# A change to a kernel

A Trainium2 kernel in raw Bass. Each change is traced through the code before it is run; then its result is given, and at the end why.

## The inputs

From the reference program:

~~~python
kernel_name = 'mk_flamingo_gated_d1_seqx_r2_d109e3'
~~~

The reference program's inputs, by name, type and shape:

~~~text
x: float32 [8, 512, 2048]
ctx_4096: float32 [8, 512, 2048]
mask_Bx1x4096_ff1: float32 [8, 1, 2048]
g_xattn: float32 [1]
g_ffn: float32 [1]
L0_xattn_Wq: float32 [256, 512]
L0_xattn_bq: float32 [256]
L0_xattn_Wk: float32 [256, 512]
L0_xattn_bk: float32 [256]
L0_xattn_Wv: float32 [256, 512]
L0_xattn_bv: float32 [256]
L0_xattn_Wo: float32 [512, 256]
L0_xattn_bo: float32 [512]
L0_ffn_W_res: float32 [16, 2048]
L0_ffn_W_pre: float32 [4, 2048]
L0_ffn_W_post: float32 [4, 2048]
L0_ffn_H_res_base: float32 [4, 4]
L0_ffn_H_pre_base: float32 [4]
L0_ffn_H_post_base: float32 [4]
L0_ffn_gate: float32 [1]
L0_ffn_W_branch: float32 [512, 512]
~~~

## The kernel

This version passes the check below. Parts that the changes do not touch are left out, as marked.

~~~python
from contextlib import ExitStack
import concourse.bass as bass
from concourse import mybir
F32 = mybir.dt.float32
BF16 = mybir.dt.bfloat16
ALU = mybir.AluOpType
ACT = mybir.ActivationFunctionType
AX = mybir.AxisListType
P = 128
B, D, S = 8, 512, 2048
W = 128
HEADS, DH = 8, 32
E = HEADS * DH
DT = D // P
ET = E // P
HPT = P // DH
CH = 4 * W
NC = S // CH
WPC = CH // W
UPC = WPC * ET
UNITS = NC * UPC
NG = B * NC
NU = B * UNITS
SCALE = float(DH) ** -0.5
NEG = -float(2 ** 40)
LN_EPS = 1e-5
RMS_EPS = 1.1920929e-07
N = 4
C = S // N
NL = 32
ITERS = 50
TAU = 0.1
SEG = 10
LG = 4
ROWS = 3 * DH
STACKED = 16 * (6 * HPT + 1)
SC = S // P
RETURNS = range(SEG, ITERS, SEG)
SMALL = 10 + 3 * len(RETURNS)
FIRST, LAST = -2 * UPC, NU + UNITS + 8
T_AT = 6
STAT_AT = 8
SELECT_AT = 11
SINK_AT = 12
SINK_PER_STEP = 3
XPRE_AT = [26, 28, 30, 32]
OUT_AT = [29, 31, 33, 35]
XS_AT = 3
XS = DT * 4
def ffn_step(g):
    f = (g - T_AT) // UNITS - 1
    return f, g - UNITS * (f + 1)
def chunk_step(g):
    return g // UPC, g % UPC
def project_at(g):
    G, r = chunk_step(g)
    made = []
    if 0 <= G + 1 < NG:
        made += {0: [("q", G + 1, 0)], 1: [("q", G + 1, 1)], 2: [("k", G + 1, 0)], 3: [("k", G + 1, 1)],
                 6: [("v", G + 1, 0)], 7: [("v", G + 1, 1)]}.get(r, [])
    if 0 <= G - 1 < NG and r in (4, 5):
        made += [("o", G - 1, 2 * (r - 4)), ("o", G - 1, 2 * (r - 4) + 1)]
    return made
def banked_at(g):
    made = project_at(g)
    if g == -1:
        made.append(("csum", 0, 0))
    f, e = ffn_step(g)
    if 0 <= f < B:
        if T_AT <= e < T_AT + SC // LG:
            made += [("t", f, LG * (e - T_AT) + j) for j in range(LG)]
        if e == SELECT_AT:
            made.append(("sel", f, 0))
        if e - 1 in XPRE_AT:
            made.append(("pre", f, XPRE_AT.index(e - 1)))
    return made
BANKED = [x for g in range(FIRST, LAST) for x in banked_at(g)]
PLACE = {x: n for n, x in enumerate(BANKED)}
ORDINAL = {}
_seen = {}
# ... lines 81 to 83 left out
def bcast(ap, axis, n):
    ap = ap.unsqueeze(axis)
    shape = list(ap.shape)
    shape[axis] = n
    return ap.broadcast_to(shape)
class Chain:
    def __init__(self, eng, sem):
        self.eng, self.sem, self.n = eng, sem, 0
    def link(self, ins):
        self.n += 1
        ins.then_inc(self.sem, 1)
        self.eng.wait_ge(self.sem, self.n)
def program(nc, x, ctx4, mask_bc, mask_t, gates, wq_t, bq, wk_t, bk, wv_t, bv, wo_t, bo, wf_t, base,
            w_branch, ident, stack_i, eye4, out):
    with ExitStack() as ctx:
        def sb(name, shape, dt=F32):
            return ctx.enter_context(nc.sbuf_tensor(name, shape, dt))
        def ps(name):
            return ctx.enter_context(nc.psum_tensor(name, [P, 512], F32))
        def sem(name):
            return ctx.enter_context(nc.semaphore(name))
# ... lines 105 to 165 left out
        pre = sb("pre", [P, DT, N])
        post = sb("post", [P, DT, N])
        ffw = sb("ffw", [P, LG + 2, 512])
        otile = ffw[:, 0:N, :]
# ... lines 170 to 176 left out
        f1 = ps("f1")
        def bank(what):
            return pool_ps[PLACE[what] % 3]
# ... lines 180 to 227 left out
        x1_added = [sem(f"x1_added{i}") for i in range(2)]
        bias_ready = sem("bias_ready")
        lg_full = sem("lg_full")
        lg_copied = sem("lg_copied")
        small_req = sem("small_req")
        small_done = sem("small_done")
        xp_first = sem("xp_first")
        xpre_ready = sem("xpre_ready")
        y_full = sem("y_full")
        coef_ready = sem("coef_ready")
        acc_ready = sem("acc_ready")
        out_ready = sem("out_ready")
        out_stored = [sem(f"out_stored{i}") for i in range(2)]
        dve_setup = sem("dve_setup")
        dve_att = sem("dve_att")
        dve_ffn = sem("dve_ffn")
        xr = x.rearrange("b (t p) s -> b p t s", p=P)
        cr = ctx4.rearrange("b (t p) s -> b p t s", p=P)
        outr = out.rearrange("b (t p) s -> b t p s", p=P)
        SMALL_LOADS = [(bq_sb[:], bq), (bk_sb[:], bk), (bv_sb[:], bv), (bo_sb[:], bo), (base_sb[:], base),
                       (id_sb[:], ident), (sti[:], stack_i), (eye_sb[:], eye4), (gate_sb[:], gates)]
        block = ctx.enter_context(nc.Block())
        def cols(G):
            return slice(G % NC * CH, (G % NC + 1) * CH)
        def o_part(G, et, m):
            both = o_sb[:, G % 2, et, :].bitcast(BF16)
            return both[:, m * CH:(m + 1) * CH]
        def place(k):
            G, r = divmod(k, UPC)
            return G, r // ET, r % ET
        def sink_steps(e):
            its = [1 + SINK_PER_STEP * (e - SINK_AT) + part for part in range(SINK_PER_STEP)]
            return [it if e >= SINK_AT and it < ITERS else None for it in its]
        @block.sync
        def _(sp):
            def load_xc(G):
                sp.dma_start(xc[:], xr[G // NC, :, :, cols(G)]).then_inc(xc_loaded, 16)
            def load_ctx(G):
                sp.dma_start(ctx_raw[:], cr[G // NC, :, :, cols(G)]).then_inc(ctx_loaded, 16)
            def load_mask(G):
                sp.dma_start(maskbc[:, G % NC, :], mask_bc[G // NC:G // NC + 1, cols(G)].broadcast_to([P, CH])
                             ).then_inc(mask_loaded[G % NC], 16)
            def load_maskt(b):
                sp.dma_start(maskt[:, b % 2, :], mask_t[b]).then_inc(maskt_loaded[b % 2], 16)
            def load_xs(b, p):
                q = XS * (b - 1) + p
                if q >= 2:
                    sp.wait_ge(xs_taken, q - 1)
                t, j = divmod(p, 4)
                sp.dma_start(xs[:, q % 2, :], xr[b, :, t, j * 512:(j + 1) * 512]).then_inc(xs_loaded[q % 2], 16)
            def stack(G, dst, blocks):
                for r, (src, part) in enumerate(blocks):
                    for h in range(HPT):
                        sp.dma_start(dst[r * DH:(r + 1) * DH, G % 2, :, h, :],
                                     src[h * DH:(h + 1) * DH, part, :, :]).then_inc(stack_loaded[G % 2], 16)
            def load_w(i, src, loaded):
                sp.dma_start(w_raw[i].rearrange("p (t e) -> p t e", t=src.shape[0] // P),
                             src.rearrange("(t p) e -> p t e", p=P)).then_inc(loaded, 16)
            def load_x0(t):
                sp.dma_start(x1[1][:, t, :], xr[0, :, t, :]).then_inc(x0_loaded[t], 16)
# ... lines 288 to 295 left out
            load_xc(0)
            for G in range(NC - 1):
                load_mask(G)
            load_maskt(0)
# ... lines 300 to 304 left out
            sp.dma_start(wb[:], w_branch.rearrange("(t p) e -> p t e", p=P)).then_inc(ffn_loaded, 16)
            for g in range(FIRST, NU):
                G, r = chunk_step(g)
                b, u = divmod(g, UNITS)
                if r == 0 and 1 <= G + 2 < NG:
                    sp.wait_ge(x_split, DT * (G + 2))
                    load_xc(G + 2)
                if g >= 0 and u < XS and b + 1 < B:
                    load_xs(b + 1, u)
                if r == 2 and 0 <= G + 1 < NG:
                    sp.wait_ge(qk_ready, 4 * (G + 1) + 2)
                    stack(G + 1, q_st, ((q_hl, 0), (q_hl, 1), (q_hl, 0)))
                if r == 4 and 0 <= G + 1 < NG:
                    sp.wait_ge(qk_ready, 4 * (G + 1) + 4)
                    stack(G + 1, k_st, ((k_hl, 0), (k_hl, 0), (k_hl, 1)))
                    sp.wait_ge(negrow_ready, G + 2)
                    sp.dma_start(k_st[ROWS:ROWS + 1, (G + 1) % 2].rearrange("p t h j -> p (t h) j"),
                                 bcast(neg_row[:], 1, HEADS)).then_inc(stack_loaded[(G + 1) % 2], 16)
                if r == 5 and 1 <= G + 2 < NG:
                    sp.wait_ge(ctx_split, G + 2)
                    load_ctx(G + 2)
                if r == 6 and NC <= G + 4 and G + 3 < NG:
                    if G > 0:
                        sp.wait_ge(wo_read, DT * G)
                    load_mask(G + 3)
                if u == UPC + 6 and g >= 0 and b + 2 < B:
                    sp.wait_ge(bias_ready, b + 1)
                    load_maskt(b + 2)
        @block.gpsimd
        def _(pool):
            def norm_x(G, t):
                if t == 0:
                    pool.wait_ge(xc_loaded, 16 * (G + 1))
                    pool.wait_ge(xstat_ready, G // NC + 1)
                nc.gpsimd.tensor_scalar(xc[:, t, :], xc[:, t, :], ra[:, 2, t:t + 1], ra[:, 4, t:t + 1],
                                        ALU.mult, ALU.add).then_inc(x_norm, 1)
            def split_x(G, t):
                pool.wait_ge(x_norm, DT * G + t + 1)
                pool.wait_ge(x_hi, DT * G + t + 1)
                nc.gpsimd.tensor_tensor(x_hl[:, 1, t, :], xc[:, t, :], x_hl[:, 0, t, :], ALU.subtract
                                        ).then_inc(x_split, 1)
            def split_ctx(G, t):
                pool.wait_ge(ctx_hi, DT * G + t + 1)
                ins = nc.gpsimd.tensor_tensor(ctx_hl[:, 1, t, :], ctx_raw[:, t, :], ctx_hl[:, 0, t, :], ALU.subtract)
                if t == DT - 1:
                    ins.then_inc(ctx_split, 1)
            def add_x(G, h):
                pool.wait_ge(wo_read, DT * G + 2 * h + 2)
                if G:
                    pool.wait_ge(x1_added[h], 16 * G)
                b = G // NC
                pool.dma_start(x1[b % 2][:, 2 * h:2 * h + 2, cols(G)], xr[b, :, 2 * h:2 * h + 2, cols(G)],
                               accum_op=ALU.add).then_inc(x1_added[h], 16)
            def store(f, t, pair):
                pool.wait_ge(out_ready, f * (2 * DT) + 2 * t + pair + 1)
                half = slice(2 * pair * C, 2 * (pair + 1) * C)
                pool.dma_start(outr[f, t, :, half], otile[:, 2 * pair:2 * pair + 2, :].rearrange("p n c -> p (n c)")
                               ).then_inc(out_stored[pair], 16)
            pool.memset(q_st[ROWS:ROWS + 1], 1.0).then_inc(zeroed, 1)
            pool.wait_ge(zeroed, 1)
            for g in range(FIRST, LAST):
                G, r = chunk_step(g)
                if 0 <= G + 2 < NG and r >= 4:
                    split_x(G + 2, r - 4)
                if 0 <= G + 2 < NG and 3 <= r < 3 + DT:
                    norm_x(G + 2, r - 3)
                if 0 <= G + 1 < NG and 1 <= r <= DT:
                    split_ctx(G + 1, r - 1)
                if 0 <= G - 1 < NG and r in (5, 6):
                    add_x(G - 1, r - 5)
                f, e = ffn_step(g)
                if 0 <= f < B:
                    for t in range(DT):
                        for pair in range(2):
                            if e == OUT_AT[t] + pair:
                                store(f, t, pair)
            for pair in range(2):
                pool.wait_ge(out_stored[pair], 16 * DT * B)
        @block.tensor
        def _(pe):
            PARTS = ((0, 0), (0, 1), (1, 0))
            def bank_free(what):
                n = PLACE[what]
                if n < 3:
                    return
                kind, c, i = BANKED[n - 3]
                if kind == "q":
                    pe.wait_ge(qk_ready, 4 * c + i + 1)
                elif kind == "k":
                    pe.wait_ge(qk_ready, 4 * c + 2 + i + 1)
                elif kind == "v":
                    pe.wait_ge(v_ready, 2 * c + i + 1)
                elif kind == "o":
                    pe.wait_ge(wo_read, DT * c + i + 1)
                elif kind == "t":
                    pe.wait_ge(t_copied, SC * c + i + 1)
                elif kind == "sel":
                    pe.wait_ge(sel_read, c + 1)
                elif kind == "pre":
                    pe.wait_ge(xt_copied, DT * c + i + 1)
                else:
                    pe.wait_ge(csum_read, 1)
            def project_x(what):
                kind, G, i = what
                w = {"q": wq, "k": wk}[kind]
                if i == 0 and kind == "q":
                    pe.wait_ge(x_split, DT * (G + 1))
                if G == 0 and i == 0:
                    pe.wait_ge(w_split, 1 if kind == "q" else 2)
                for t in range(DT):
                    for a, m in PARTS:
                        ins = nc.tensor.matmul(bank(what)[:], w[:, a, t, i * P:(i + 1) * P], x_hl[:, m, t, :],
                                               start=(t == 0 and a + m == 0), stop=(t == DT - 1 and a == 1))
                ins.then_inc(bank_full, 1)
# ... lines 419 to 432 left out
            def output(what):
                kind, G, t = what
                if t == 0:
                    pe.wait_ge(gelu_done, ET * (G + 1))
                if t == 0 and G == 0:
                    pe.wait_ge(w_split, 4)
                for et in range(ET):
                    for a, m in PARTS:
                        ins = nc.tensor.matmul(bank(what)[:], wo[:, a, et, t * P:(t + 1) * P], o_part(G, et, m),
                                               start=(et == 0 and a + m == 0), stop=(et == ET - 1 and a == 1))
                ins.then_inc(bank_full, 1)
            def sum_w(what):
                pe.wait_ge(ffn_loaded, 32)
                pe.wait_ge(consts_ready, 1)
                for k in range(SC):
                    ins = nc.tensor.matmul(bank(what)[:, 0:NL], ones[:], wf[:, k, :], start=(k == 0),
                                           stop=(k == SC - 1))
                ins.then_inc(bank_full, 1)
            def transpose_x(what):
                kind, f, k = what
                if k % LG == 0:
                    for h in range(2):
                        pe.wait_ge(x1_added[h], 16 * (NC * f + k // LG + 1))
                if f == 0 and k == 0:
                    pe.wait_ge(small_loaded, 16 * len(SMALL_LOADS))
                for t in range(DT):
                    ins = nc.tensor.transpose(bank(what)[:, t * P:(t + 1) * P], x1[f % 2][:, t, k * P:(k + 1) * P],
                                              id_sb[:])
                ins.then_inc(bank_full, 1)
            def select(what):
                kind, f, i = what
                pe.wait_ge(lg_copied, f + 1)
                for t in range(DT):
                    ins = nc.tensor.matmul(bank(what)[:, t * NL:(t + 1) * NL], lgs[:, t * P:(t + 1) * P], sti[:],
                                           start=True, stop=True)
                ins.then_inc(bank_full, 1)
            def transpose_pre(what):
                kind, f, t = what
                pe.wait_ge(xpre_ready, DT * f + t + 1)
                for j in range(C // P):
                    ins = nc.tensor.transpose(bank(what)[:, j * P:(j + 1) * P], xpre[:, j * P:(j + 1) * P], id_sb[:])
                ins.then_inc(bank_full, 1)
# ... lines 475 to 510 left out
                                     probs[:, k % 2, h * W:(h + 1) * W], start=True, stop=True)
                for h in range(HPT):
                    rows = slice(h * DH, (h + 1) * DH)
                    ins = nc.tensor.matmul(av_ps[rows, W:2 * W], ones[:, 0:DH],
                                           probs[:, k % 2, h * W:(h + 1) * W], start=True, stop=True)
                ins.then_inc(av_full, 1)
            def logits(f, n):
                pe.wait_ge(t_copied, SC * f + LG * (n + 1))
                if f and n == 0:
                    pe.wait_ge(out_ready, f * (2 * DT))
                for j in range(LG):
                    ins = nc.tensor.matmul(f1[j * NL:(j + 1) * NL, :], wf[:, LG * n + j, :], ffw[:, j, :],
                                           start=(n == 0), stop=(n == SC // LG - 1))
                ins.then_inc(lg_full, 1)
            def branch(f, t):
                pe.wait_ge(xt_copied, DT * f + t + 1)
                if t:
                    pe.wait_ge(out_ready, f * (2 * DT) + 2 * t)
                for j in range(C // P):
                    ins = nc.tensor.matmul(f1[:], xpt[:, j * P:(j + 1) * P], wb[:, j, :],
                                           start=(j == 0), stop=(j == C // P - 1))
                ins.then_inc(y_full, 1)
            for g in range(FIRST, LAST):
                if 0 <= g < NU:
                    scores(g)
                if 0 <= g - 1 < NU:
                    scores_t(g - 1)
                if 0 <= g - 2 < NU:
                    values(g - 2)
                f, e = ffn_step(g)
                if 0 <= f < B:
                    if T_AT < e <= T_AT + SC // LG:
                        logits(f, e - T_AT - 1)
                    if e in OUT_AT:
                        branch(f, OUT_AT.index(e))
                for what in banked_at(g):
                    bank_free(what)
                    if what[0] in "qk":
                        project_x(what)
                    elif what[0] == "v":
                        project_ctx(what)
                    elif what[0] == "o":
                        output(what)
                    elif what[0] == "t":
                        transpose_x(what)
                    elif what[0] == "sel":
                        select(what)
                    elif what[0] == "pre":
                        transpose_pre(what)
                    else:
                        sum_w(what)
        @block.scalar
        def _(act):
            def hi_ctx(G, t):
                if t == 0:
                    act.wait_ge(ctx_loaded, 16 * (G + 1))
                    if G:
                        act.wait_ge(bank_full, PLACE["v", G - 1, 1] + 1)
                nc.scalar.activation(ctx_hl[:, 0, t, :], ctx_raw[:, t, :], ACT.Copy).then_inc(ctx_hi, 1)
            def hi_x(G, t):
                act.wait_ge(x_norm, DT * G + t + 1)
                if t == 0 and G:
                    act.wait_ge(bank_full, PLACE["k", G - 1, 1] + 1)
                nc.scalar.activation(x_hl[:, 0, t, :], xc[:, t, :], ACT.Copy).then_inc(x_hi, 1)
            def xstat(b):
                act.wait_ge(var_ready, b + 1)
                nc.scalar.activation(ra[:, 1, :], ra[:, 0, :], ACT.Ln).then_inc(rs_act, 1)
                act.wait_ge(rs_act, 2 * b + 1)
                nc.scalar.activation(ra[:, 3, :], ra[:, 1, :], ACT.Exp, scale=-0.5).then_inc(rs_act, 1)
            def read_qk(what):
                kind, G, i = what
                act.wait_ge(bank_full, PLACE[what] + 1)
                if i == 0 and kind == "q" and G:
                    act.wait_ge(stack_loaded[(G - 1) % 2], STACKED * ((G - 1) // 2 + 1))
                dst, bias = {"q": (q_hl, bq_sb), "k": (k_hl, bk_sb)}[kind]
                nc.scalar.activation(dst[:, 0, i, :], bank(what)[:], ACT.Identity, bias=bias[:, i:i + 1]
                                     ).then_inc(qk_hi, 1)
            def read_v(what):
                kind, G, i = what
                act.wait_ge(bank_full, PLACE[what] + 1)
                if i == 0 and G >= 2:
                    act.wait_ge(av_full, UPC * (G - 1))
                nc.scalar.activation(v_t[:, G % 2, 2 * i:2 * i + 2, :].rearrange("p w e -> p (w e)"), bank(what)[:],
                                     ACT.Copy).then_inc(v_ready, 1)
            def exp_scores(k):
                b, w = divmod(k // ET, S // W)
                if k % UNITS == 0:
                    act.wait_ge(bias_ready, b + 1)
                act.wait_ge(st_full, k + 1)
                if k >= 2:
                    act.wait_ge(av_full, k - 1)
                nc.scalar.activation(probs[:, k % 2, :], st_ps[k % 2][:], ACT.Exp,
                                     bias=key_bias[:, b % 2, w:w + 1], scale=SCALE).then_inc(exp_done, 1)
            def inverse_den(k):
                act.wait_ge(av_full, k + 1)
                if k >= 2:
                    act.wait_ge(o_done, k - 1)
                nc.scalar.activation(lnden[:, k % 2, :], av_ps[:, W:2 * W], ACT.Ln).then_inc(ln_done, 1)
                act.wait_ge(ln_done, k + 1)
                nc.scalar.activation(rden[:, k % 2, :], lnden[:, k % 2, :], ACT.Exp, scale=-1.0
                                     ).then_inc(rden_done, 1)
            def gelu(G):
                nc.scalar.preload_act_table_set("gelu_and_others")
                act.wait_ge(o_done, UPC * (G + 1))
                for et in range(ET):
                    if G:
                        act.wait_ge(gelu_done, ET * (G - 1) + et + 1)
                    nc.scalar.activation(g_sb[:, et, :], o_sb[:, G % 2, et, :], ACT.Gelu,
                                         bias=bv_sb[:, et:et + 1]).then_inc(gelu_hi, 1)
                    act.wait_ge(gelu_hi, 2 * (ET * G + et) + 1)
                    nc.scalar.activation(o_part(G, et, 0), g_sb[:, et, :], ACT.Copy).then_inc(gelu_hi, 1)
                nc.scalar.preload_act_table_set("natural_log_exp_and_others")
            def copy_t(what):
                kind, f, k = what
                act.wait_ge(bank_full, PLACE[what] + 1)
                if k < LG and f:
                    for pair in range(2):
                        act.wait_ge(out_stored[pair], 16 * DT * f)
                if k >= LG and k % LG == 0:
                    act.wait_ge(lg_full, SC // LG * f + k // LG)
                nc.scalar.activation(ffw[:, k % LG, :], bank(what)[:], ACT.Copy).then_inc(t_copied, 1)
            def copy_lg(f):
                act.wait_ge(lg_full, SC // LG * (f + 1))
                nc.scalar.activation(lgs, f1[:], ACT.Copy).then_inc(lg_copied, 1)
            exp_k = (ke[:], zl[:], ACT.Exp, 1.0)
            ln_sum = (sln[:], ssum[:], ACT.Ln, 1.0)
# ... lines 637 to 643 left out
            def answer(f, start, n):
                for i in range(start, start + n):
                    dst, src, func, scale = asked[i]
                    act.wait_ge(small_req, SMALL * f + i + 1)
                    nc.scalar.activation(dst, src, func, scale=scale).then_inc(small_done, 1)
            def first_products(f, t):
                if t == 0:
                    act.wait_ge(coef_ready, 2 * f + 1)
                else:
                    act.wait_ge(bank_full, PLACE["pre", f, t - 1] + 1)
                nc.scalar.activation(xpre, x1[f % 2][:, t, 0:C], ACT.Identity, bias=rb[:, 6, t:t + 1],
                                     scale=pre[:, t, 0:1]).then_inc(xp_first, 1)
            def copy_pre(what):
                kind, f, t = what
                act.wait_ge(bank_full, PLACE[what] + 1)
                if t:
                    act.wait_ge(y_full, DT * f + t)
                nc.scalar.activation(xpt, bank(what)[:], ACT.Copy).then_inc(xt_copied, 1)
            def first_out(f, t, pair):
                if t == 0 and pair == 0:
                    act.wait_ge(coef_ready, 2 * f + 2)
                if t:
                    act.wait_ge(out_stored[pair], 16 * (DT * f + t))
                for i in range(2 * pair, 2 * pair + 2):
                    nc.scalar.activation(otile[:, i, :], x1[f % 2][:, t, 0:C], ACT.Identity, bias=ccon[:, t, i:i + 1],
                                         scale=cmat[:, t, i, 0:1]).then_inc(acc_ready, 1)
            def w_parts(i, dst, loaded):
                if i < 3:
                    act.wait_ge(loaded, 16)
                else:
                    act.wait_ge(wo_scaled, 1)
                nc.scalar.activation(dst[:, 0].rearrange("p t e -> p (t e)"), w_raw[i], ACT.Copy).then_inc(w_hi, 1)
# ... lines 676 to 683 left out
            for g in range(FIRST, LAST):
                G, r = chunk_step(g)
                b, u = divmod(g, UNITS)
                f, e = ffn_step(g)
                banked = banked_at(g)
                if 0 <= g - 1 < NU:
                    exp_scores(g - 1)
                if 0 <= g - 2 < NU:
                    inverse_den(g - 2)
                for what in banked:
                    if what[0] in "qk":
                        read_qk(what)
                    elif what[0] == "v":
                        read_v(what)
                if 0 <= G + 1 < NG and r < DT:
                    hi_ctx(G + 1, r)
                if 0 <= G + 2 < NG and r >= 4:
                    hi_x(G + 2, r - 4)
                if g == FIRST + UPC + 3:
                    w_parts(2, wv, wv_loaded)
                if g == -2:
                    w_parts(3, wo, wo_loaded)
                if 0 <= G - 1 < NG and r == 2:
                    gelu(G - 1)
                if g >= 0 and u == XS + 2 and b + 1 < B:
                    xstat(b + 1)
                if 0 <= f < B:
                    for what in banked:
                        if what[0] == "t":
                            copy_t(what)
                        elif what[0] == "pre":
                            copy_pre(what)
                    if e == T_AT + SC // LG:
                        copy_lg(f)
                    if e == STAT_AT:
                        answer(f, 0, 4)
                    if e == SELECT_AT:
                        answer(f, 4, 6)
                    for n, it in enumerate(RETURNS):
                        if it in sink_steps(e):
                            answer(f, 10 + 3 * n, 3)
                    if e + 1 in XPRE_AT:
                        first_products(f, XPRE_AT.index(e + 1))
                    for t in range(DT):
                        for pair in range(2):
                            if e + 1 == OUT_AT[t] + pair:
                                first_out(f, t, pair)
        @block.vector
        def _(dve):
# ... lines 733 to 735 left out
            def newton(chain, r, guess, value, work):
                chain.link(nc.vector.tensor_tensor(work, guess, guess, ALU.mult))
                chain.link(nc.vector.tensor_tensor(work, work, value, ALU.mult))
                chain.link(nc.vector.tensor_scalar(work, work, -0.5, 1.5, ALU.mult, ALU.add))
                chain.link(nc.vector.tensor_tensor(r, guess, work, ALU.mult))
            def stat_piece(b, p):
                q = XS * (b - 1) + p
                dve.wait_ge(xs_loaded[q % 2], 16 * (q // 2 + 1))
                nc.vector.bn_stats(bn_a[:, p // 4, p % 4, :], xs[:, q % 2, :]).then_inc(xs_taken, 1)
            def variance(b):
                if b:
                    dve.wait_ge(xs_taken, XS * b)
                nc.vector.memset(spare[:, 0:1], 0.0)
                for t in range(DT):
                    ins = nc.vector.bn_aggr(mv_a[:, t, :], bn_a[:, t].rearrange("p j s -> p (j s)"))
                ca.link(ins)
                nc.vector.tensor_scalar(ra[:, 0, :], mv_a[:, :, 1], LN_EPS, None, ALU.add).then_inc(var_ready, 1)
            def xstat(b):
                dve.wait_ge(rs_act, 2 * b + 2)
                newton(ca, ra[:, 2, :], ra[:, 3, :], ra[:, 0, :], ra[:, 1, :])
                nc.vector.scalar_tensor_tensor(out=ra[:, 4, :], in0=mv_a[:, :, 0], scalar=-1.0, in1=ra[:, 2, :],
                                               op0=ALU.mult, op1=ALU.mult).then_inc(xstat_ready, 1)
            def low_qk(what):
                kind, G, i = what
                m = 4 * G + 2 * "qk".index(kind) + i
                dve.wait_ge(qk_hi, m + 1)
                dst, bias = {"q": (q_hl, bq_sb), "k": (k_hl, bk_sb)}[kind]
                nc.vector.scalar_tensor_tensor(out=dst[:, 1, i, :], in0=bank(what)[:], scalar=bias[:, i:i + 1],
                                               in1=dst[:, 0, i, :], op0=ALU.add, op1=ALU.subtract
                                               ).then_inc(qk_ready, 1)
            def bias_row(b):
                dve.wait_ge(maskt_loaded[b % 2], 16 * (b // 2 + 1))
                nc.vector.tensor_scalar(key_bias[:, b % 2, :], maskt[:, b % 2, :], 0.0, NEG * SCALE,
                                        ALU.is_le, ALU.mult).then_inc(bias_ready, 1)
            def mask_row(G):
                dve.wait_ge(mask_loaded[G % NC], 16 * (G // NC + 1))
                if G:
                    dve.wait_ge(stack_loaded[(G - 1) % 2], STACKED * ((G - 1) // 2 + 1))
                nc.vector.tensor_scalar(neg_row[:], maskbc[0:1, G % NC, :], 0.0, NEG, ALU.is_le, ALU.mult
                                        ).then_inc(negrow_ready, 1)
            def maximum(k):
                dve.wait_ge(s_full, k + 1)
                if k >= 2:
                    dve.wait_ge(st_full, k - 1)
                nc.vector.tensor_reduce(negm[:, k % 2, :], s_ps[:].rearrange("p (h j) -> p h j", h=HPT),
                                        AX.X, ALU.max, negate=True).then_inc(max_done, 1)
            def divide(k):
                G, w, et = place(k)
                dve.wait_ge(rden_done, k + 1)
                if k % UPC == 0 and G >= 2:
                    dve.wait_ge(bank_full, PLACE["o", G - 2, DT - 1] + 1)
                nc.vector.tensor_tensor(o_sb[:, G % 2, et, w * W:(w + 1) * W], av_ps[:, 0:W], rden[:, k % 2, :],
                                        ALU.mult).then_inc(o_done, 1)
            def read_wo(what):
                kind, G, t = what
                dve.wait_ge(bank_full, PLACE[what] + 1)
                if t == 0 and G // NC >= 2 and G % NC == 0:
                    dve.wait_ge(out_ready, (G // NC - 1) * (2 * DT))
                nc.vector.scalar_tensor_tensor(out=x1[G // NC % 2][:, t, cols(G)], in0=bank(what)[:],
                                               scalar=bo_sb[:, t:t + 1], in1=maskbc[:, G % NC, :],
                                               op0=ALU.add, op1=ALU.mult).then_inc(wo_read, 1)
            def low_gelu(G, et):
                n = ET * G + et
                dve.wait_ge(gelu_hi, 2 * n + 2)
                nc.vector.tensor_tensor(o_part(G, et, 1), g_sb[:, et, :], o_part(G, et, 0), ALU.subtract
                                        ).then_inc(gelu_done, 1)
            small = [0]
            def ask(ins):
                small[0] += 1
                ins.then_inc(small_req, 1)
                dve.wait_ge(small_done, small[0])
            def stat_b(G, h):
                f, w = divmod(G, NC)
                dve.wait_ge(x1_added[h], 16 * (G + 1))
                for t in (2 * h, 2 * h + 1):
                    ins = nc.vector.bn_stats(bn_b[:, t, w, :], x1[f % 2][:, t, cols(G)])
                if w == NC - 1:
                    cf.link(ins)
# ... lines 814 to 832 left out
            def over_j(v):
                return bcast(v, 3, N)
            def over_i(v):
                return bcast(v, 2, N)
# ... lines 837 to 860 left out
            def sinkhorn_first(f):
                cf.link(nc.vector.tensor_scalar(zl[:].rearrange("p t i j -> p t (i j)"), logit[:, :, 0:N * N],
                                                1.0 / TAU, None, ALU.mult))
                for z, e in ((zl[:], ke[:]), (zcol, kcol)):
                    cf.link(nc.vector.tensor_reduce(m_t, z, AX.X, ALU.max))
                    ask(nc.vector.tensor_tensor(z, z, bcast(m_t, 3, N), ALU.subtract))
                    ask(nc.vector.tensor_reduce(s_t, e, AX.X, ALU.add))
                    less = nc.vector.tensor_tensor(z, z, bcast(l_t, 3, N), ALU.subtract)
                    if e is kcol:
                        ask(less)
                    else:
                        cf.link(less)
            def sinkhorn(f, it):
                kpc = kp[:].rearrange("p t i j -> p t j i")
                if it % SEG == 1:
                    cf.link(nc.vector.tensor_reduce(s_t, ke[:], AX.X, ALU.add))
                else:
                    cf.link(nc.vector.tensor_tensor(kp[:], ke[:], over_i(sv[:]), ALU.mult))
                    cf.link(nc.vector.tensor_reduce(s_t, kp[:], AX.X, ALU.add))
                cf.link(nc.vector.reciprocal(sa[:], s_t))
                cf.link(nc.vector.tensor_tensor(kp[:], ke[:], over_j(sa[:]), ALU.mult))
                cf.link(nc.vector.tensor_reduce(s_t, kpc, AX.X, ALU.add))
                made = nc.vector.reciprocal(sv[:], s_t)
                if it not in RETURNS:
                    cf.link(made)
                else:
                    ask(made)
                    ask(nc.vector.tensor_tensor(zl[:], zl[:], over_i(l_t), ALU.add))
                    ask(nc.vector.tensor_tensor(zl[:], zl[:], over_j(l_t), ALU.add))
                if it == ITERS - 1:
                    coefficients(f)
            def coefficients(f):
# ... lines 893 to 895 left out
                cf.link(nc.vector.tensor_scalar(flat, flat, gt[:, 2:3], None, ALU.mult))
                cf.link(nc.vector.tensor_tensor(flat, flat, bcast(eye_g[:], 1, DT), ALU.add))
                cf.link(nc.vector.tensor_scalar(flat, flat, gt[:, 1:2], None, ALU.mult))
                cf.link(nc.vector.tensor_reduce(s_t, kp[:], AX.X, ALU.add))
                cf.link(nc.vector.tensor_tensor(ccon[:], s_t, bcast(rb[:, 6, :], 2, N), ALU.mult))
                cf.link(nc.vector.tensor_tensor(flat, flat, bcast(rb[:, 3, :], 2, N * N), ALU.mult))
                nc.vector.tensor_tensor(cmat[:].rearrange("p t i j -> p t (i j)"), flat, bcast(eye_sb[:], 1, DT),
                                        ALU.add).then_inc(coef_ready, 1)
                dve.wait_ge(coef_ready, 2 * f + 2)
            def make_xpre(f, t):
                dve.wait_ge(xp_first, DT * f + t + 1)
                for n in range(1, N):
                    ins = nc.vector.scalar_tensor_tensor(out=xpre, in0=x1[f % 2][:, t, n * C:(n + 1) * C],
                                                         scalar=pre[:, t, n:n + 1], in1=xpre,
                                                         op0=ALU.mult, op1=ALU.add)
                    if n < N - 1:
                        cf.link(ins)
                ins.then_inc(xpre_ready, 1)
            def make_out(f, t, pair):
                streams = range(2 * pair, 2 * pair + 2)
                for j in range(1, N):
                    for i in streams:
                        if j == 1:
                            dve.wait_ge(acc_ready, f * (DT * N) + t * N + i + 1)
                        ins = nc.vector.scalar_tensor_tensor(out=otile[:, i, :], in0=x1[f % 2][:, t, j * C:(j + 1) * C],
                                                             scalar=cmat[:, t, i, j:j + 1], in1=otile[:, i, :],
                                                             op0=ALU.mult, op1=ALU.add)
                    cf.link(ins)
                if pair == 0:
                    dve.wait_ge(y_full, DT * f + t + 1)
                for i in streams:
                    ins = nc.vector.scalar_tensor_tensor(out=otile[:, i, :], in0=f1[:], scalar=post[:, t, i:i + 1],
                                                         in1=otile[:, i, :], op0=ALU.mult, op1=ALU.add)
                ins.then_inc(out_ready, 1)
            def low_w(i, dst):
                dve.wait_ge(w_hi, i + 1)
                nc.vector.tensor_tensor(dst[:, 1].rearrange("p t e -> p (t e)"), w_raw[i],
                                        dst[:, 0].rearrange("p t e -> p (t e)"), ALU.subtract).then_inc(w_split, 1)
            nc.vector.memset(ones[:], 1.0).then_inc(consts_ready, 1)
            for t in range(DT):
                dve.wait_ge(x0_loaded[t], 16)
                for j in range(4):
# ... lines 938 to 945 left out
            dve.wait_ge(gates_act, 2)
            cs.link(nc.vector.tensor_scalar(gt[:, 5:6], gt[:, 4:5], 1.0, None, ALU.add))
            cs.link(nc.vector.reciprocal(gt[:, 2:3], gt[:, 5:6]))
            cs.link(nc.vector.tensor_scalar(gt[:, 3:4], gt[:, 2:3], -1.0, 1.0, ALU.mult, ALU.add))
            cs.link(nc.vector.tensor_scalar(eye_g[:], eye_sb[:], gt[:, 3:4], None, ALU.mult))
            cs.link(nc.vector.tensor_scalar(bo_sb[:], bo_sb[:], gt[:, 0:1], None, ALU.mult))
            for g in range(FIRST, LAST):
                G, r = chunk_step(g)
                b, u = divmod(g, UNITS)
                f, e = ffn_step(g)
                its = sink_steps(e) if 0 <= f < B else [None] * SINK_PER_STEP
                banked = banked_at(g)
                if 0 <= g < NU:
                    maximum(g)
                if its[0] is not None:
                    sinkhorn(f, its[0])
                if 0 <= g - 2 < NU:
                    divide(g - 2)
                if its[1] is not None:
                    sinkhorn(f, its[1])
                for what in banked:
                    if what[0] in "qk":
                        low_qk(what)
                    elif what[0] == "o":
                        read_wo(what)
                if r == 0 and 0 <= G + 1 < NG and (G + 1) % NC == 0:
                    bias_row((G + 1) // NC)
                if r == 3 and 0 <= G + 1 < NG:
                    mask_row(G + 1)
                if 0 <= G - 1 < NG and r in (2, 3):
                    low_gelu(G - 1, r - 2)
                if 0 <= G - 1 < NG and r == 7:
                    stat_b(G - 1, 0)
                if 0 <= G - 2 < NG and r == 0:
                    stat_b(G - 2, 1)
                if g >= 0 and 2 <= u < XS + 2 and b + 1 < B:
                    stat_piece(b + 1, u - 2)
                if g >= 0 and u == XS + 1 and b + 1 < B:
                    variance(b + 1)
                if g >= 0 and u == XS + 2 and b + 1 < B:
                    xstat(b + 1)
                if g == FIRST + UPC + 3:
                    low_w(2, wv)
                if g == -3:
# ... lines 990 to 997 left out
                if 0 <= f < B:
                    if e == STAT_AT:
                        stat_finish(f)
                    if e == SELECT_AT:
# ... lines 1002 to 1012 left out
_OUTS = [((B, D, S), "float32")]
def kernel(x, ctx_4096, mask_Bx1x4096_ff1, g_xattn, g_ffn, L0_xattn_Wq, L0_xattn_bq, L0_xattn_Wk, L0_xattn_bk,
# ... lines 1015 to 1020 left out
    A = np.asarray
    def rows(v):
        return np.broadcast_to(A(v).reshape(1, -1), (P, A(v).size))
    mask = A(mask_Bx1x4096_ff1)[:, 0, :]
    pad = np.zeros((NL - N * N - 2 * N, S), np.float32)
    ordered = [
# ... lines 1027 to 1033 left out
        A(L0_ffn_W_branch), np.eye(P, dtype=np.float32), np.tile(np.eye(NL, dtype=np.float32), (4, 1)),
        rows(np.eye(N, dtype=np.float32)),
# ... lines 1036 to 1038 left out
    for i, a in enumerate(ordered):
        a = np.ascontiguousarray(a)
        arrays[f"in_{i}_dram"] = a
        args.append(nc.dram_tensor(f"in_{i}_dram", a.shape, _mybir.dt.from_np(a.dtype), kind="ExternalInput").ap())
    for i, (shape, dtype) in enumerate(_OUTS):
        dt = _mybir.dt.from_np(np.dtype(dtype))
        args.append(nc.dram_tensor(f"out_{i}_dram", shape, dt, kind="ExternalOutput").ap())
# ... lines 1046 to 1049 left out
~~~

## The check

Each version is built for the chip and then run in the instruction-level simulator with its race detector on. The run must end, and the outputs must be finite and agree with the reference within bounds. A version can fail by a data race, a semaphore race, a deadlock, NaN or inf, wrong values, a read of memory that it has not written, or a refusal by the build. The simulator fills memory that was never written with NaN and refuses most reads of bytes that still belong to an earlier tile.

## Change 1, to the kernel above

~~~diff
--- before.py
+++ after.py
@@ -39,7 +39,7 @@
 SMALL = 10 + 3 * len(RETURNS)
 FIRST, LAST = -2 * UPC, NU + UNITS + 8
 T_AT = 6
-STAT_AT = 8
+STAT_AT = 9
 SELECT_AT = 11
 SINK_AT = 12
 SINK_PER_STEP = 3
@@ -62,13 +62,14 @@
         made += [("o", G - 1, 2 * (r - 4)), ("o", G - 1, 2 * (r - 4) + 1)]
     return made
 def banked_at(g):
-    made = project_at(g)
+    made = []
+    f, e = ffn_step(g)
+    if 0 <= f < B and T_AT <= e < T_AT + SC // LG:
+        made += [("t", f, LG * (e - T_AT) + j) for j in range(LG)]
+    made += project_at(g)
     if g == -1:
         made.append(("csum", 0, 0))
-    f, e = ffn_step(g)
     if 0 <= f < B:
-        if T_AT <= e < T_AT + SC // LG:
-            made += [("t", f, LG * (e - T_AT) + j) for j in range(LG)]
         if e == SELECT_AT:
             made.append(("sel", f, 0))
         if e - 1 in XPRE_AT:
@@ -234,6 +235,7 @@
         xp_first = sem("xp_first")
         xpre_ready = sem("xpre_ready")
         y_full = sem("y_full")
+        y_read = sem("y_read")
         coef_ready = sem("coef_ready")
         acc_ready = sem("acc_ready")
         out_ready = sem("out_ready")
@@ -311,19 +313,19 @@
                     load_xc(G + 2)
                 if g >= 0 and u < XS and b + 1 < B:
                     load_xs(b + 1, u)
-                if r == 2 and 0 <= G + 1 < NG:
+                if r == 3 and 0 <= G + 1 < NG:
                     sp.wait_ge(qk_ready, 4 * (G + 1) + 2)
                     stack(G + 1, q_st, ((q_hl, 0), (q_hl, 1), (q_hl, 0)))
-                if r == 4 and 0 <= G + 1 < NG:
+                if r == 5 and 0 <= G + 1 < NG:
                     sp.wait_ge(qk_ready, 4 * (G + 1) + 4)
                     stack(G + 1, k_st, ((k_hl, 0), (k_hl, 0), (k_hl, 1)))
                     sp.wait_ge(negrow_ready, G + 2)
                     sp.dma_start(k_st[ROWS:ROWS + 1, (G + 1) % 2].rearrange("p t h j -> p (t h) j"),
                                  bcast(neg_row[:], 1, HEADS)).then_inc(stack_loaded[(G + 1) % 2], 16)
-                if r == 5 and 1 <= G + 2 < NG:
+                if r == 6 and 1 <= G + 2 < NG:
                     sp.wait_ge(ctx_split, G + 2)
                     load_ctx(G + 2)
-                if r == 6 and NC <= G + 4 and G + 3 < NG:
+                if r == 7 and NC <= G + 4 and G + 3 < NG:
                     if G > 0:
                         sp.wait_ge(wo_read, DT * G)
                     load_mask(G + 3)
@@ -370,8 +372,8 @@
                     norm_x(G + 2, r - 3)
                 if 0 <= G + 1 < NG and 1 <= r <= DT:
                     split_ctx(G + 1, r - 1)
-                if 0 <= G - 1 < NG and r in (5, 6):
-                    add_x(G - 1, r - 5)
+                if 0 <= G - 1 < NG and r in (6, 7):
+                    add_x(G - 1, r - 6)
                 f, e = ffn_step(g)
                 if 0 <= f < B:
                     for t in range(DT):
@@ -517,7 +519,7 @@
             def logits(f, n):
                 pe.wait_ge(t_copied, SC * f + LG * (n + 1))
                 if f and n == 0:
-                    pe.wait_ge(out_ready, f * (2 * DT))
+                    pe.wait_ge(y_read, DT * f)
                 for j in range(LG):
                     ins = nc.tensor.matmul(f1[j * NL:(j + 1) * NL, :], wf[:, LG * n + j, :], ffw[:, j, :],
                                            start=(n == 0), stop=(n == SC // LG - 1))
@@ -525,7 +527,7 @@
             def branch(f, t):
                 pe.wait_ge(xt_copied, DT * f + t + 1)
                 if t:
-                    pe.wait_ge(out_ready, f * (2 * DT) + 2 * t)
+                    pe.wait_ge(y_read, DT * f + t)
                 for j in range(C // P):
                     ins = nc.tensor.matmul(f1[:], xpt[:, j * P:(j + 1) * P], wb[:, j, :],
                                            start=(j == 0), stop=(j == C // P - 1))
@@ -541,8 +543,6 @@
                 if 0 <= f < B:
                     if T_AT < e <= T_AT + SC // LG:
                         logits(f, e - T_AT - 1)
-                    if e in OUT_AT:
-                        branch(f, OUT_AT.index(e))
                 for what in banked_at(g):
                     bank_free(what)
                     if what[0] in "qk":
@@ -559,6 +559,8 @@
                         transpose_pre(what)
                     else:
                         sum_w(what)
+                if 0 <= f < B and e in OUT_AT:
+                    branch(f, OUT_AT.index(e))
         @block.scalar
         def _(act):
             def hi_ctx(G, t):
@@ -913,19 +915,27 @@
                 ins.then_inc(xpre_ready, 1)
             def make_out(f, t, pair):
                 streams = range(2 * pair, 2 * pair + 2)
+                if pair:
+                    for i in streams:
+                        dve.wait_ge(acc_ready, f * (DT * N) + t * N + i + 1)
+                        ins = nc.vector.scalar_tensor_tensor(out=otile[:, i, :], in0=f1[:], scalar=post[:, t, i:i + 1],
+                                                             in1=otile[:, i, :], op0=ALU.mult, op1=ALU.add)
+                    ins.then_inc(y_read, 1)
+                    dve.wait_ge(y_read, DT * f + t + 1)
                 for j in range(1, N):
                     for i in streams:
-                        if j == 1:
+                        if j == 1 and pair == 0:
                             dve.wait_ge(acc_ready, f * (DT * N) + t * N + i + 1)
                         ins = nc.vector.scalar_tensor_tensor(out=otile[:, i, :], in0=x1[f % 2][:, t, j * C:(j + 1) * C],
                                                              scalar=cmat[:, t, i, j:j + 1], in1=otile[:, i, :],
                                                              op0=ALU.mult, op1=ALU.add)
-                    cf.link(ins)
+                    if j < N - 1 or pair == 0:
+                        cf.link(ins)
                 if pair == 0:
                     dve.wait_ge(y_full, DT * f + t + 1)
-                for i in streams:
-                    ins = nc.vector.scalar_tensor_tensor(out=otile[:, i, :], in0=f1[:], scalar=post[:, t, i:i + 1],
-                                                         in1=otile[:, i, :], op0=ALU.mult, op1=ALU.add)
+                    for i in streams:
+                        ins = nc.vector.scalar_tensor_tensor(out=otile[:, i, :], in0=f1[:], scalar=post[:, t, i:i + 1],
+                                                             in1=otile[:, i, :], op0=ALU.mult, op1=ALU.add)
                 ins.then_inc(out_ready, 1)
             def low_w(i, dst):
                 dve.wait_ge(w_hi, i + 1)
@@ -954,30 +964,27 @@
                 b, u = divmod(g, UNITS)
                 f, e = ffn_step(g)
                 its = sink_steps(e) if 0 <= f < B else [None] * SINK_PER_STEP
-                banked = banked_at(g)
                 if 0 <= g < NU:
                     maximum(g)
                 if its[0] is not None:
                     sinkhorn(f, its[0])
+                for what in banked_at(g - 1):
+                    if what[0] in "qk":
+                        low_qk(what)
+                    elif what[0] == "o":
+                        read_wo(what)
                 if 0 <= g - 2 < NU:
                     divide(g - 2)
                 if its[1] is not None:
                     sinkhorn(f, its[1])
-                for what in banked:
-                    if what[0] in "qk":
-                        low_qk(what)
-                    elif what[0] == "o":
-                        read_wo(what)
                 if r == 0 and 0 <= G + 1 < NG and (G + 1) % NC == 0:
                     bias_row((G + 1) // NC)
-                if r == 3 and 0 <= G + 1 < NG:
+                if r == 4 and 0 <= G + 1 < NG:
                     mask_row(G + 1)
                 if 0 <= G - 1 < NG and r in (2, 3):
                     low_gelu(G - 1, r - 2)
-                if 0 <= G - 1 < NG and r == 7:
-                    stat_b(G - 1, 0)
-                if 0 <= G - 2 < NG and r == 0:
-                    stat_b(G - 2, 1)
+                if 0 <= G - 2 < NG and r in (0, 1):
+                    stat_b(G - 2, r)
                 if g >= 0 and 2 <= u < XS + 2 and b + 1 < B:
                     stat_piece(b + 1, u - 2)
                 if g >= 0 and u == XS + 1 and b + 1 < B:
~~~

### Trace

1. The diff, in order.
   - `STAT_AT` goes from 8 to 9, which moves `stat_finish` and `answer(f, 0, 4)`.
   - `banked_at` now lists the four "t" entries before `project_at(g)`. This touches `BANKED`, `PLACE`, and the ring of three banks `pool_ps`.
   - A semaphore `y_read` is added.
   - On sync, the `stack` of q moves r 2→3, the `stack` of k with `neg_row` 4→5, `load_ctx` 5→6, and `load_mask` 6→7.
   - On gpsimd, `add_x` moves from r 5,6 to 6,7.
   - In `logits` and `branch`, the waits on `out_ready` become waits on `y_read`, guarding `f1`.
   - On PE, `branch` is issued after the banked loop.
   - In `make_out`, pair 1 adds `f1` first and increments `y_read`, and its last link on `cf` goes.
   - On DVE, `low_qk` and `read_wo` use `banked_at(g - 1)`, `mask_row` moves to r 4, and `stat_b` moves to r 0,1 of G-2.
   - The scalar block has no hunk.

2. Constants: DT=4, ET=2, UPC=8, NC=4, UNITS=32, NG=32, NU=256, SC=16, LG=4, FIRST=-16, LAST=296. `ffn_step(38)` gives f = (38-6)//32-1 = 0 and e = 6. Since UNITS is a multiple of 8, e%8 = r.

3. The DVE shift for q and k. PE makes q0 at r=0, q1 at r=1, k0 at r=2, k1 at r=3. Where only q1 and k0 are banked between q0 and k1, `bank_free` for k1 asks for the bank three places back, q0, hence `qk_ready` 4G+1. DVE now gives that in iteration r=1, after `maximum(g)`, whose `s_full` comes from `scores(g)`, issued by PE before its banked loop. At r=5, o2 needs k1 (DVE iteration r=4) where only o0 and o1 are banked between them, and o3 needs o0 (DVE iteration r=5, after `maximum`). PE issued that iteration's `scores` earlier, so no cycle forms. The body of `scores` is left out; only its place in the loop is used.

4. The sync shift. q's `stack` at r=3 waits for `qk_ready` 4(G+1)+2, given in DVE iteration r=2. k's at r=5 needs both k parts (iteration 4) and `negrow_ready`, from `mask_row` at r=4. Both are produced before the next chunk's scores need them.

5. The new order of "t" is run by hand at its first use, g=38. Here G=4, r=6, so `project_at(38)` returns `[("v", 5, 0)]`. At e=6, `banked_at(38)` is now t0, t1, t2, t3, v(5,0). With n for t0, the places are n, n+1, n+2, n+3, n+4, and t3 shares t0's bank. Before the change the list was v, t0, t1, t2, t3.

6. PE at g=38. `for what in banked_at(g): bank_free(what)` takes t0, t1 and t2, which wait on older entries: o1, o2 and o3 of the previous step. Those are released by `wo_read` in DVE iterations up to g=38. After t2, `bank_full` can stand at n+3. For t3, `BANKED[n+3-3]` is t0, so the wait is `pe.wait_ge(t_copied, SC * c + i + 1)`, that is `t_copied` >= 1. PE is one stream in program order, so v(5,0) cannot be issued before that wait passes.

7. Who increments `t_copied`? Only `copy_t` on the scalar engine. Does the scalar loop reach `copy_t(t0)` before it needs v? At g=38 its order is `exp_scores(37)`, `inverse_den(36)`, then this loop: `for what in banked: if what[0] in "qk": read_qk(what) elif what[0] == "v": read_v(what)`. The loop with `copy_t` stands further down, under `if 0 <= f < B`. So `read_v(("v", 5, 0))` comes first.

8. `read_v` does `act.wait_ge(bank_full, PLACE[what] + 1)`, which is n+5. `bank_full` counts one per banked entry, and PE has reached at most n+3. It needs t3 and v, and t3 needs `t_copied` 1, which stands behind `read_v` on the same engine. PE waits on ACT for `t_copied`, and ACT waits on PE for `bank_full`.

9. Could another instruction break the cycle? `t_copied` starts at 0 and f=0, so no earlier value can pass. The printed scalar loop calls `copy_t` in one place only. The omitted lines before that loop are setup, and the reads of x1 in `transpose_x` depend on `transpose_x` itself. In the old order, v came at place n and t0 at n+1. `read_v` then needed only v, and ACT went straight on to the copies that t3 needs, so that order had no cycle. Faster or slower engines make no difference, since every edge is a semaphore count or program order.

10. Does the run reach g=38? `exp_scores(37)` needs `scores_t(37)`, and `inverse_den(36)` needs `values(36)`. Both are issued by PE at g=38 ahead of the banked loop, and `values(36)` uses the exponential made by ACT at g=37. t0's wait on `x1_added` for chunk 0 is met by `add_x(0, h)` at g=14 and 15. `add_x` asks for `wo_read` 2 and 4, given in DVE iterations g=13 and 14. Nothing printed fails earlier.

11. `y_read`: pair 1 of t increments it once per (f, t), reaching 4f+t+1. `branch(f, t)` waits for 4f+t, and `logits` for 4f at the next f. Pair 0's reads of `f1` come earlier in the DVE stream. The Trainium skill calls the VectorE queue strict FIFO, and the next wait is on the last of the later reads, so `f1` is not overwritten early. Pair 1 also relies on `y_full`, which pair 0 already waited for. `otile` written with `f1` is read at j=1 only after `dve.wait_ge(y_read, DT * f + t + 1)`.

12. `branch` after the banked loop at e=29: `pre` for t=1 is banked at e=29 too. It needs `xpre_ready` 4f+2, which does not depend on `branch(f, 0)`. ACT's `copy_pre` for t=1 waits for `y_full` 4f+1, which `branch(f, 0)` gives after the transpose. No cycle appears there either.

13. `STAT_AT`=9 is g%8=1, and `stat_b(4f+3, 1)` sits in that same iteration ahead of `stat_finish(f)`, so the last piece is in order. The body of `stat_finish` is left out.

14. Weighing: the cycle of steps 6 to 8 holds on every schedule and at the first t group. No race or wrong value was found ahead of it. The run is forecast to stop at g=38, with PE held on `t_copied` >= 1 and the scalar engine held on `bank_full` for v(5,0).

Verdict before the run: it deadlocks (chance of passing: 3 in 100).

### Result

The version deadlocked.

~~~text
DeadlockException: Deadlock detected!
simulate(): machine quiescent with 15 timeline(s) still parked — deadlock:
  Core 0: ACT waits for PE, PE waits for ACT.
  Core 0: ACT is stuck at I-15112 (EventSemaphore, just before kernel.py:595): bank_full (Sem140) is 54 and must be >= 56. PE I-4230 (Matmult, kernel.py:461) would add 1, but comes 3 instructions after I-4227, where PE is stuck; 434 more instructions would add to it.
  Core 0: PE is stuck at I-4227 (Matmult, kernel.py:461): t_copied (Sem136) is 0 and must be >= 1. ACT I-15117 (Activation, kernel.py:633) would add 1, but comes 3 instructions after I-15112, where ACT is stuck; 127 more instructions would add to it.
  Core 0: PL is stuck at I-1578 (TensorTensor, kernel.py:346): x_hi (Sem130) is 26 and must be >= 27. ACT I-15115 (Activation, kernel.py:576) would add 1, but comes 2 instructions after I-15112, where ACT is stuck; 101 more
~~~

## Trying a fix

Steps 6 to 8 found this cycle. ACT waits at `bank_full` 54 for 56, which is `read_v`; PE waits at `t_copied` 0 for 1, which is t3's `bank_free`. The PL line, cut off, follows from ACT. The repair has to drain the banks on ACT in `banked_at` order.

~~~diff
--- before.py
+++ after.py
@@ -698,4 +698,6 @@
                     elif what[0] == "v":
                         read_v(what)
+                    elif what[0] == "t":
+                        copy_t(what)
                 if 0 <= G + 1 < NG and r < DT:
                     hi_ctx(G + 1, r)
@@ -712,7 +714,5 @@
                 if 0 <= f < B:
                     for what in banked:
-                        if what[0] == "t":
-                            copy_t(what)
-                        elif what[0] == "pre":
+                        if what[0] == "pre":
                             copy_pre(what)
                     if e == T_AT + SC // LG:
~~~

`copy_t` for t0 to t3 now precedes `read_v`, so t3 and v get their banks; the same order covers q0 and q1 at e=8 and 9. The copies also precede `hi_ctx` and `hi_x`, but the transposes need only earlier `add_x` calls, and t14 needs q0 from DVE before `stat_finish`. The risk is a race or wait in left-out lines that the deadlock hid. A pass is likely. Chance of passing: 83 in 100.

The patched version passed the check.

The run confirms that ACT and PE get past g=38 and that the outputs agree; the patched version was not run on a chip. The patch cures the fault, because ACT now drains v, t, q and k entries in the order PE fills them. It gives up issuing `hi_x` (e=6, 7) and `hi_ctx` (e=8, 9) ahead of the step's copies. No other printed place needs mending. The words "has to" before the patch are too strict: at g=38 it is enough that t0 and t1 are copied before `read_v` waits, since v(5,0) at place n+4 needs the bank of t1 and t3 needs that of t0. Full list order is the simple way to meet this at every step.

## Why change 1 failed

The deciding rule comes from the code: with three banks, a reader on one in-order stream must not wait for an entry while it still has to read one that lies three or more places earlier. Before the change v or q stood ahead of the t entries of its step, so the two loops of ACT matched the list.

A chip would hang too: every edge is a semaphore count or stream order, and the Trainium skill's hang page names unsatisfiable semaphore waits as a cause.

The trace in hindsight. The forecast was right, by the real cause; steps 6 to 8 decided it.

Step 6 is false in a detail: "o1, o2 and o3 of the previous step". Only o2 and o3 are banked at g=37; o1 is banked at g=36. The waits are met either way.

Step 9 is false where it says the reads of x1 "depend on `transpose_x` itself": `transpose_x` waits on `x1_added`, which `add_x` on gpsimd raises.

Steps 3, 10 and 13 touch the left-out bodies of `scores`, `scores_t`, `values` and `stat_finish`. The stop confirms that the run reaches g=38. The doubts of steps 11 to 13 lie past it in the failing run; the patched version keeps those edits and passes.

To carry over. When the fill order of a shared ring of PSUM banks changes, check every engine that drains several kinds of entry, especially where separate loops over one list serve different kinds: it must not wait for an entry while it still has to drain one that lies the ring's depth or more places earlier. Draining in the new order is always enough for that; a smaller swap can also be safe. Compare the ring depth with the number of entries the producer must fill before the consumer's first wait can pass.
